# A change to a kernel

A Trainium2 kernel in raw Bass. Each change is traced through the code before it is run; then its result is given, and at the end why.

## The inputs

From the reference program:

~~~python
kernel_name = 'mk_adj_resnorm_d2_adj_256_8a5bd3'
~~~

The reference program's inputs, by name, type and shape:

~~~text
x: float32 [8, 2048, 256]
adj: int32 [2048, 2048]
L0_gnn_Wq: float32 [256, 256]
L0_gnn_bq: float32 [256]
L0_gnn_Wk: float32 [256, 256]
L0_gnn_bk: float32 [256]
L0_gnn_Wv: float32 [256, 256]
L0_gnn_bv: float32 [256]
L0_gnn_Wo: float32 [256, 256]
L0_gnn_bo: float32 [256]
L0_gnn_gamma: float32 [256]
L0_gnn_beta: float32 [256]
L1_gnn_W: float32 [256, 256]
L1_gnn_a: float32 [512, 1]
~~~

## The kernel

This version passes the check below. Parts that the changes do not touch are left out, as marked.

~~~python
from contextlib import ExitStack
import concourse.bass as bass
from concourse import mybir
ALU = mybir.AluOpType
ACT = mybir.ActivationFunctionType
F32 = mybir.dt.float32
F32R = mybir.dt.float32r
BF16 = mybir.dt.bfloat16
I32 = mybir.dt.int32
I8 = mybir.dt.int8
P = 128
HEADS = 4
CLIP = 10.0
EPS = 1e-5
ALPHA = 0.2
BIG = 1.0e38
CW = 512
RING = 8
LAG = 4
SEG = 256
def layer0(nc, x, xT, adjT, wqT, wkT, wvT, woT, bq, bk, bv, bo, gamma, beta, x1):
    B, N, F = x.shape
    KB = F // P
    DH = F // HEADS
    PAIRS = HEADS // 2
    JB = N // P
    NC = N // CW
    T = CW // P
    ROUNDS = NC * PAIRS
# ... lines 30 to 63 stand in the diff
        def sem(name):
            return ctx.enter_context(nc.semaphore(name))
        clip_hi = sb("clip_hi", [P, JB, N], I8)
        x_cols = sb("x_cols", [P, KB, N])
        k_split = sb("k_split", [P, HEADS, N], F32R)
        v_rows = sb("v_rows", [P, JB, F])
        q_hi = sb("q_hi", [P, 2, HEADS, CW], F32R)
        q_lo = sb("q_lo", [P, 2, HEADS, CW], F32R)
        probs = sb("probs", [P, RING, 2, CW])
        psums = sb("psums", [P, 2, 2, CW])
        inv_den = sb("inv_den", [P, 2, CW])
        seg_ctx = sb("seg_ctx", [P, 2, CW])
        ctx_t = sb("ctx_t", [P, 2, PAIRS, CW])
        x_rows = sb("x_rows", [P, 2, T, F])
        res = sb("res", [P, 2, T, F])
        wq = sb("wq", [P, KB, F])
        wk = sb("wk", [P, KB, F])
        wv = sb("wv", [P, KB, F])
        wo = sb("wo", [P, KB, F])
        bq_c = sb("bq_c", [P, PAIRS])
        bk_c = sb("bk_c", [P, PAIRS])
        bv_r = sb("bv_r", [P, F])
        bo_r = sb("bo_r", [P, F])
        gamma_r = sb("gamma_r", [P, F])
        beta_r = sb("beta_r", [P, F])
        ones = sb("ones", [P, HALF])
        bn = sb("bn", [P, 2, T, 6])
# ... lines 91 to 96 left out
        sc_ps = ctx.enter_context(nc.psum_tensor("sc_ps", [P, 2, 2, CW], F32))
        ctx_ps = ctx.enter_context(nc.psum_tensor("ctx_ps", [P, 2, CW], F32))
        den_ps = ctx.enter_context(nc.psum_tensor("den_ps", [P, CW], F32))
        prj_ps = ctx.enter_context(nc.psum_tensor("prj_ps", [P, CW], F32))
        s_w = sem("weights_loaded")
        s_adj = [sem(f"adj_loaded{i}") for i in range(4)]
        s_flag = sem("adj_flagged")
        s_ones = sem("ones_set")
        s_xT = sem("x_cols_loaded")
        s_x = [sem("x_rows_loaded0"), sem("x_rows_loaded1")]
        s_xfree = sem("x_rows_used")
        s_fill = sem("slot_filled")
        s_read = sem("slot_read")
        s_khi = sem("k_hi_ready")
        s_klo = sem("k_lo_ready")
        s_v = sem("v_ready")
        s_prj = sem("prj_filled")
        s_prjfree = sem("prj_read")
        s_qhi = sem("q_hi_ready")
        s_qlo = sem("q_lo_ready")
        s_exp = sem("probs_ready")
        s_pv = sem("context_added")
        s_pool = sem("segment_summed")
        s_den = sem("den_ready")
        s_ln = sem("den_logged")
        s_inv = sem("den_inverted")
        s_norm = sem("segment_normed")
        s_acc = sem("segment_added")
        s_xb = sem("x_plus_bo")
        s_xbeta = sem("x_plus_beta")
        s_bn = [sem("stats_1"), sem("stats_2")]
        s_ag = [sem("mean_var_1"), sem("mean_var_2")]
        s_ve = [sem("var_eps_1"), sem("var_eps_2")]
        s_pw = [sem("rstd_1"), sem("rstd_2")]
        s_rs = [sem("nmr_1"), sem("nmr_2")]
        s_n = [sem("normed_1"), sem("normed_2")]
        s_gam = sem("times_gamma")
        s_z = sem("plus_x")
        s_x1 = [sem("x1_stored0"), sem("x1_stored1")]
        def head_rows(hh):
            return slice(HALF * hh, HALF * hh + HALF)
        stage = probs[:, :, :, :].rearrange("p (s a) h i -> p s (a h i)", s=4).bitcast(I32)
        adj_v = adjT.rearrange("(q a p) (c i) -> c q p a i", p=P, a=4, i=CW)
        block = ctx.enter_context(nc.Block())
        @block.sync
        def _(sp):
            for w, d in ((wk, wkT), (wv, wvT), (wq, wqT), (wo, woT)):
                sp.dma_start(w[:, :, :], d.rearrange("(k p) o -> p k o", p=P)).then_inc(s_w, 16)
            sp.dma_start(x_cols[:, :, :], xT[0].rearrange("(k p) n -> p k n", p=P)).then_inc(s_xT, 16)
            for i in range(NC * 4):
                if i >= 4:
                    sp.wait_ge(s_flag, 2 * (i - 3))
# ... lines 149 to 179 stand in the diff
            pool.memset(minus_half[:, :], -0.5).then_inc(s_ones, 1)
            pool.wait_ge(s_ones, 2)
# ... lines 182 to 219 stand in the diff
                act.dma_start(t[:, :], d.partition_broadcast(P)).then_inc(s_w, 16)
            with nc.allow_non_contiguous_dma(reason="256 biases, once"):
                act.dma_start(bq_c[:, :], bq.rearrange("(k p) -> p k", p=P)).then_inc(s_w, 16)
# ... lines 223 to 275 stand in the diff
                    norm(b, NC - 2, t, 1)
# ... lines 277 to 282 stand in the diff
            pe.sem_inc(s_den, 2)
# ... lines 284 to 381 stand in the diff
            dve.sem_inc(s_prjfree, 1)
            dve.sem_inc(s_norm, 2)
# ... lines 384 to 546 stand in the diff
                offset(b, c - 1, 1)
                add_beta(b, c, 0)
                add_beta(b, c, 1)
# ... lines 550 to 557 stand in the diff
                    times_gamma(b, c, half)
# ... lines 559 to 567 stand in the diff
    JB = N // P
    NC = N // CW
    T = CW // P
    STEPS = NC * JB
    ERING = 8
    AHEAD = 3
    OUT_BANKS = 6
    TU, SU, WU = KB * NC, NC, JB
    USES = TU + SU + WU
    use_at = {u + 2 if u < TU + SU else 14 + (u - TU - SU) * 27 // JB: u for u in range(USES)}
    TAKEN = 4
    assert len(use_at) == USES and max(use_at) + TAKEN < STEPS - AHEAD
    assert NC * T == JB and B % 2 == 0 and B >= 4
    LATE = 3
    def max_at(j):
        return 21 + j * 27 // JB
    ROWS_AT = (53, 55, 57, 59)
    def count(b, per, n=0):
        i, s = b
        return i * (2 * per) + (s * per + n)
    def of_batch(d, b):
        i, s = b
        return d.rearrange("(i s) n f -> i s n f", s=2)[i + s // 2, s % 2]
    def following(b):
        return b[0], b[1] + 1
    def chunk_before(b, c):
        return (b, c - 1) if c else ((b[0], b[1] - 1), NC - 1)
    def run(engine, steps, prologue, tail):
        prologue()
        steps((0, 0), [0], False, True)
        with engine.Fori(0, B // 2 - 1) as i:
# ... lines 599 to 606 left out
    with ExitStack() as ctx:
        def sb(name, shape, dt=F32):
            return ctx.enter_context(nc.sbuf_tensor(name, shape, dt))
        def sem(name):
            return ctx.enter_context(nc.semaphore(name))
        mask = sb("mask", [P, JB, N], BF16)
        x_in = sb("x_in", [P, JB, F])
        x_cols = sb("x1_cols", [P, KB, N])
# ... lines 615 to 631 left out
        bn = sb("bn1", [P, T, 6])
# ... lines 633 to 640 left out
        stage = e[:, :, :].rearrange("p (s a) i -> p s (a i)", s=2).bitcast(I32)
        prep_ps = ctx.enter_context(nc.psum_tensor("prep_ps", [P, 2, CW], F32))
        out_ps = ctx.enter_context(nc.psum_tensor("out_ps", [P, OUT_BANKS, CW], F32))
        s_w = sem("b_weights_loaded")
        s_adj = [sem(f"b_adj_loaded{i}") for i in range(2)]
# ... lines 646 to 649 left out
        s_x = sem("x1_loaded")
# ... lines 651 to 670 left out
        s_bn = sem("b_stats")
        s_ag = sem("b_mean_var")
        s_ve = sem("b_var_eps")
        s_pw = sem("b_rstd")
        s_rs = sem("b_nmr")
# ... lines 676 to 717 left out
            def tail(b):
                store_chunk(b, NC - 1)
                for s in s_st:
                    sp.wait_ge(s, 16 + 16 * B * NC // 2)
# ... lines 722 to 745 left out
            def inverse_deviation(b, c):
                pool.wait_ge(s_ve, count(b, NC, c + 1))
                pool.tensor_tensor(rstd[:, :], var_eps[:, :], minus_half[:, :], ALU.pow).then_inc(s_pw, 1)
            def prologue():
                for j in range(JB):
                    if j % 4 == 0:
                        pool.wait_ge(s_mask, NC * (j // 4 + 1))
                    diag = mask[:, j, j * P:(j + 1) * P]
                    pool.affine_select(out=diag, in_=diag, compare_op=ALU.not_equal, fill=0.0,
                                       base=0, pattern=[[-1, P]], channel_multiplier=1).then_inc(s_diag, 1)
                reduce((0, 0))
# ... lines 757 to 763 left out
            def tail(b):
                residual(b, NC - 1)
                inverse_deviation(b, NC - 1)
# ... lines 767 to 814 left out
            def prologue():
                for u in range(USES):
                    take((0, 0), u)
                for n in range(AHEAD):
                    low_side((0, 0), n)
# ... lines 820 to 839 left out
            def tail(b):
                scale_h(b, NC - 1)
                exp_h(b, NC - 1)
                for t in range(T):
                    norm_h(b, NC - 1, t)
# ... lines 845 to 873 left out
            def prologue():
                for u in range(USES):
                    prepare((0, 0), u)
# ... lines 877 to 952 left out
            def invert(b, c):
                dve.wait_ge(s_mm, count(b, STEPS, ERING + (c + 1) * JB))
                for t in BANK_ORDER:
                    dve.reciprocal(rden[:, c % 2, t:t + 1], out_ps[:, bank(c, t), F:F + 1]).then_inc(s_rd, 1)
# ... lines 957 to 960 left out
            def stats(b, c, t):
                dve.wait_ge(s_r, count(b, NC, c + 1))
                dve.bn_stats(bn[:, t, :], h[:, c % 2, t, :]).then_inc(s_bn, 1)
            def variance(b, c):
                dve.wait_ge(s_bn, count(b, NC * T, T * (c + 1)))
                dve.memset(tick[:, :], 0.0)
                for t in range(T):
                    dve.bn_aggr(mv[:, t, :], bn[:, t, :]).then_inc(s_ag, 1)
                dve.wait_ge(s_ag, count(b, NC * T, T * (c + 1)))
                dve.tensor_scalar(var_eps[:, :], mv[:, :, 1], EPS, None, ALU.add).then_inc(s_ve, 1)
            def offset(b, c):
                dve.wait_ge(s_pw, count(b, NC, c + 1))
                dve.scalar_tensor_tensor(out=nmr[:, :], in0=mv[:, :, 0], scalar=-1.0, in1=rstd[:, :],
                                         op0=ALU.mult, op1=ALU.mult).then_inc(s_rs, 1)
# ... lines 975 to 1030 left out
            def tail(b):
                c = NC - 1
                invert(b, c)
                elu(b, c)
                for t in range(T):
                    stats(b, c, t)
                variance(b, c)
                offset(b, c)
            run(dve, steps, prologue, tail)
def build(nc, x, xT, adjT, wqT, wkT, wvT, woT, bq, bk, bv, bo, gamma, beta, W, a, out):
    x1 = nc.dram_tensor("x1", tuple(x.shape), F32, kind="Internal").ap()
# ... lines 1042 to 1065 left out
~~~

## The check

Each version is built for the chip and then run in the instruction-level simulator with its race detector on. The run must end, and the outputs must be finite and agree with the reference within bounds. A version can fail by a data race, a semaphore race, a deadlock, NaN or inf, wrong values, a read of memory that it has not written, or a refusal by the build. The simulator fills memory that was never written with NaN and refuses most reads of bytes that still belong to an earlier tile. The race detector takes semaphore waits and drains, with what follows from them, as order. Queue order serves between TensorE's matmuls and transposes, except in the row-tile case below; on another engine it does not order a compute instruction's write after an earlier compute instruction's read, whatever the distance. It also counts as data races, when nothing orders them, two engines on one PSUM bank and 32-partition quadrant, reads included; two matmuls from different row tiles of one tiling mode into one bank and quadrant; and two Pool instructions in which different Q7 cores both read or both write the same 16 partitions, the cores being counted from each operand's start partition. A wait on an engine's compute instruction covers its earlier compute instructions. Most reads of SBUF or PSUM bytes last written under another tensor's name are refused, padding included.

## Change 1, to the kernel above

~~~diff
--- before.py
+++ after.py
@@ -30,34 +30,48 @@
     STEPS = ROUNDS * JB
     HALF = P // 2
     LIM = CLIP * DH ** 0.5
-    KU = NC
-    VU = JB // T
-    USES = KU + VU + STEPS
     SJ = SEG // P
     SEGS = STEPS // SJ
     RSEGS = JB // SJ
     D_AT, I_AT, M_AT, A_AT = 5, 5, 7, 3
-    assert SJ == 2
-    PRJ = PAIRS * NC + T * NC
-    q_use, wo_use, count = {}, {}, 0
-    for p in range(PAIRS):
-        q_use[0, p] = count
-        count += 1
-    for c in range(NC):
+    VU = JB // 2
+    V_AHEAD = VU - 3
+    assert SJ == 2 and NC == 4 and JB == 16 and B >= 2
+    uses = {(0, 0): ("v", 5), (0, 1): ("k", 0, 1), (0, 3): ("v", 6), (0, 4): ("k", 1, 1), (0, 6): ("v", 7),
+            (0, 7): ("k", 2, 1), (0, 9): ("k", 3, 1), (1, 0): ("q", 1, 0), (1, 6): ("q", 1, 1)}
+    for c in range(1, NC):
         if c + 1 < NC:
-            q_use[c + 1, 0] = count
-            count += 1
-        if c >= 1:
-            for t in range(T):
-                wo_use[c - 1, t] = count
-                count += 1
-        if c + 1 < NC:
-            q_use[c + 1, 1] = count
-            count += 1
-    for t in range(T):
-        wo_use[NC - 1, t] = count
-        count += 1
-    assert count == PRJ
+            uses.update({(PAIRS * c + p, 0): ("q", c + 1, p) for p in range(PAIRS)})
+    uses.update({(PAIRS * c, 11 + t): ("o", t) for c in range(NC) for t in range(T)})
+    NEXT = {(6, 0): ("q", 0, 0), (6, 6): ("q", 0, 1), (7, 0): ("k", 0, 0), (7, 2): ("k", 1, 0),
+            (7, 4): ("k", 2, 0), (7, 6): ("k", 3, 0), (7, 7): ("v", 0), (7, 9): ("v", 1), (7, 11): ("v", 2),
+            (7, 13): ("v", 3), (7, 15): ("v", 4)}
+    order = sorted([*uses, *NEXT])
+    PRJ = len(order)
+    FIRST = len(NEXT)
+    LAST = B * PRJ
+    def count(b, per, n=0):
+        i, s = b
+        return i * per + (s * per + n)
+    def batch_of(d, b):
+        return d[b[0] + b[1]] if b[1] else d[b[0]]
+    def following(b):
+        return b[0], b[1] + 1
+    def back(b, n, per):
+        return (b, n) if n >= 0 else ((b[0], b[1] - 1), n + per)
+    def use_number(b, at, more):
+        skipped = 0 if more else sum(other < at for other in NEXT)
+        return count(b, PRJ, FIRST + order.index(at) - skipped)
+    def run(engine, prologue, chunk, tail):
+        prologue()
+        for c in range(2):
+            chunk((0, 0), c, c, True)
+        with engine.Fori(0, B - 1) as i:
+            for s, c in ((0, 2), (0, 3), (1, 0), (1, 1)):
+                chunk((i, s), c, 2, True)
+        for c in (2, 3):
+            chunk((B - 1, 0), c, 2, False)
+        tail((B - 1, 0))
     with ExitStack() as ctx:
         def sb(name, shape, dt=F32):
             return ctx.enter_context(nc.sbuf_tensor(name, shape, dt))
@@ -149,31 +163,27 @@
                 sp.dma_start(stage[:, i % 4, :].rearrange("p (a i) -> p a i", a=4),
                              adj_v[i // 4, i % 4]).then_inc(s_adj[i % 4], 16)
             def load_rows(b, c):
-                sp.wait_ge(s_xfree, b * NC + c + 1)
-                sp.dma_start(x_rows[:, c % 2, :, :], x[b, c * CW:(c + 1) * CW, :]
+                sp.wait_ge(s_xfree, count(b, NC, c + 1))
+                sp.dma_start(x_rows[:, c % 2, :, :], batch_of(x, b)[c * CW:(c + 1) * CW, :]
                              .rearrange("(t p) f -> p t f", p=P)).then_inc(s_x[c % 2], 16)
             def store_x1(b, c):
-                sp.wait_ge(s_n[1], (b * NC + c) * T + T)
-                sp.dma_start(x1[b, c * CW:(c + 1) * CW, :].rearrange("(t p) f -> p t f", p=P),
+                sp.wait_ge(s_n[1], count(b, NC * T, (c + 1) * T))
+                sp.dma_start(batch_of(x1, b)[c * CW:(c + 1) * CW, :].rearrange("(t p) f -> p t f", p=P),
                              res[:, c % 2, :, :]).then_inc(s_x1[c % 2], 16)
-            def batch(b, last):
-                load_rows(b, 0)
-                load_rows(b, 1)
-                load_rows(b, 2)
-                store_x1(b, 0)
-                load_rows(b, 3)
-                if not last:
-                    sp.wait_ge(s_prj, b * PRJ + q_use[NC - 1, 1] + 1)
-                    sp.dma_start(x_cols[:, :, :], xT[b + 1].rearrange("(k p) n -> p k n", p=P))\
-                      .then_inc(s_xT, 16)
-                store_x1(b, 1)
-                store_x1(b, 2)
-                store_x1(b, 3)
-            with sp.Fori(0, B - 1) as b:
-                batch(b, False)
-            batch(B - 1, True)
-            for s in s_x1:
-                sp.wait_ge(s, 16 + 16 * B * NC // 2)
+            def chunk(b, c, prev, more):
+                if prev == 2:
+                    store_x1(*back(b, c - 2, NC))
+                load_rows(b, c)
+                if c == 2 and more:
+                    sp.wait_ge(s_prj, use_number(b, (5, 0), more) + 1)
+                    sp.dma_start(x_cols[:, :, :], batch_of(xT, following(b))
+                                 .rearrange("(k p) n -> p k n", p=P)).then_inc(s_xT, 16)
+            def tail(b):
+                store_x1(b, NC - 2)
+                store_x1(b, NC - 1)
+                for s in s_x1:
+                    sp.wait_ge(s, 16 + 16 * B * NC // 2)
+            run(sp, lambda: None, chunk, tail)
         @block.gpsimd
         def _(pool):
             pool.memset(ones[:, :], 1.0).then_inc(s_ones, 1)
@@ -182,38 +192,40 @@
             pool.sem_inc(s_acc, 2)
             pool.sem_inc(s_pool, RING // SJ)
             def inverse_deviation(b, c, which):
-                pool.wait_ge(s_ve[which], b * NC + c + 1)
+                pool.wait_ge(s_ve[which], count(b, NC, c + 1))
                 pool.tensor_tensor(rstd[:, which, :], var_eps[:, which, :], minus_half[:, :], ALU.pow)\
                     .then_inc(s_pw[which], 1)
             def add_segment(b, q):
                 r, k = divmod(q, RSEGS)
                 c, p = divmod(r, PAIRS)
-                pool.wait_ge(s_norm, 2 + b * SEGS + q + 1)
-                pool.wait_ge(s_acc, 2 + b * SEGS + q)
+                pool.wait_ge(s_norm, count(b, SEGS, 2 + q + 1))
+                pool.wait_ge(s_acc, count(b, SEGS, 2 + q))
                 if k == 0:
                     pool.sem_inc(s_acc, 1)
                     return
                 pool.tensor_tensor(ctx_t[:, c % 2, p, :], ctx_t[:, c % 2, p, :], seg_ctx[:, q % 2, :],
                                    ALU.add).then_inc(s_acc, 1)
-            with pool.Fori(0, B) as b:
-                for q in range(SEGS):
-                    r, k = divmod(q, RSEGS)
-                    c, p = divmod(r, PAIRS)
-                    pool.wait_ge(s_den, b * SEGS + q + 1)
-                    pool.wait_ge(s_exp, b * STEPS + SJ * (q + 1))
-                    pool.tensor_tensor(psums[:, q % 2, :, :], probs[:, (SJ * q) % RING, :, :],
-                                       probs[:, (SJ * q + 1) % RING, :, :], ALU.add).then_inc(s_pool, 1)
-                    if q >= A_AT:
-                        add_segment(b, q - A_AT)
-                    if k == 1 and p == 1 and c >= 1:
-                        inverse_deviation(b, c - 1, 0)
-                    if k == 1 and p == 0 and c >= 2:
-                        inverse_deviation(b, c - 2, 1)
+            def chunk(b, c, prev, more):
+                for p in range(PAIRS):
+                    for k in range(RSEGS):
+                        q = (PAIRS * c + p) * RSEGS + k
+                        pool.wait_ge(s_den, count(b, SEGS, q + 1))
+                        pool.wait_ge(s_exp, count(b, STEPS, SJ * (q + 1)))
+                        pool.tensor_tensor(psums[:, q % 2, :, :], probs[:, (SJ * q) % RING, :, :],
+                                           probs[:, (SJ * q + 1) % RING, :, :], ALU.add).then_inc(s_pool, 1)
+                        if prev or q >= A_AT:
+                            add_segment(*back(b, q - A_AT, SEGS))
+                        if k == 1 and p == 1 and prev:
+                            inverse_deviation(*back(b, c - 1, NC), 0)
+                        if k == 1 and p == 0 and prev == 2:
+                            inverse_deviation(*back(b, c - 2, NC), 1)
+            def tail(b):
                 inverse_deviation(b, NC - 2, 1)
                 for q in range(SEGS - A_AT, SEGS):
                     add_segment(b, q)
                 inverse_deviation(b, NC - 1, 0)
                 inverse_deviation(b, NC - 1, 1)
+            run(pool, lambda: None, chunk, tail)
         @block.scalar
         def _(act):
             for t, d in ((bv_r, bv), (bo_r, bo), (gamma_r, gamma), (beta_r, beta)):
@@ -223,53 +235,66 @@
                 act.dma_start(bk_c[:, :], bk.rearrange("(k p) -> p k", p=P)).then_inc(s_w, 16)
             act.preload_act_table_set("natural_log_exp_and_others")
             act.wait_ge(s_w, 160)
-            def split_q_hi(b, c, p, k):
+            def k_hi(c, p):
+                for hh in range(2):
+                    r = head_rows(hh)
+                    act.activation(k_split[r, 2 * p + hh, c * CW:(c + 1) * CW], prj_ps[r, :], ACT.Identity,
+                                   bias=bk_c[r, p:p + 1]).then_inc(s_khi, 1)
+            def q_hi_part(c, p, k):
                 hh, d = ((0, 0), (0, 1), (1, 1), (1, 0))[k]
-                if k == 0:
-                    act.wait_ge(s_prj, b * PRJ + q_use[c, p] + 1)
                 r = head_rows(hh)
                 act.activation(q_hi[head_rows(d), c % 2, 2 * p + hh, :], prj_ps[r, :], ACT.Identity,
                                bias=bq_c[r, p:p + 1]).then_inc(s_qhi, 1)
             def norm(b, c, t, which):
                 if t == 0:
-                    act.wait_ge(s_rs[which], b * NC + c + 1)
+                    act.wait_ge(s_rs[which], count(b, NC, c + 1))
                     if which == 1:
-                        act.wait_ge(s_z, 2 * (b * NC + c) + 2)
+                        act.wait_ge(s_z, count(b, 2 * NC, 2 * c + 2))
                 act.activation(res[:, c % 2, t, :], res[:, c % 2, t, :], ACT.Identity,
                                scale=rstd[:, which, t:t + 1], bias=nmr[:, which, t:t + 1])\
                    .then_inc(s_n[which], 1)
             def invert(b, q):
-                act.wait_ge(s_den, 2 + b * SEGS + q + 1)
-                act.wait_ge(s_norm, b * SEGS + q + 1)
+                act.wait_ge(s_den, count(b, SEGS, 2 + q + 1))
+                act.wait_ge(s_norm, count(b, SEGS, q + 1))
                 act.activation(inv_den[:, q % 2, :], den_ps[:, :], ACT.Ln).then_inc(s_ln, 1)
-                act.wait_ge(s_ln, 1 + b * SEGS + q + 1)
+                act.wait_ge(s_ln, count(b, SEGS, 1 + q + 1))
                 act.activation(inv_den[:, q % 2, :], inv_den[:, q % 2, :], ACT.Exp, scale=-1.0)\
                    .then_inc(s_inv, 1)
-            with act.Fori(0, B) as b:
-                for c in range(NC):
-                    u = c
-                    act.wait_ge(s_fill, b * USES + u + 1)
-                    for h in range(HEADS):
-                        r = head_rows(h % 2)
-                        act.activation(k_split[r, h, c * CW:(c + 1) * CW], sc_ps[r, u % 2, h // 2, :],
-                                       ACT.Identity, bias=bk_c[r, h // 2:h // 2 + 1]).then_inc(s_khi, 1)
-                for p in range(PAIRS):
-                    for k in range(4):
-                        split_q_hi(b, 0, p, k)
-                for n in range(STEPS):
-                    r, j = divmod(n, JB)
-                    c, p = divmod(r, PAIRS)
-                    act.wait_ge(s_read, 2 + b * USES + KU + VU + n + 1)
-                    act.activation(probs[:, n % RING, :, :], probs[:, n % RING, :, :], ACT.Exp,
-                                   scale=DH ** -0.5).then_inc(s_exp, 1)
-                    if n >= I_AT and (n - I_AT) % SJ == 0:
-                        invert(b, (n - I_AT) // SJ)
-                    if c + 1 < NC and j <= 3:
-                        split_q_hi(b, c + 1, p, j)
-                    if c >= 1 and p == 1 and j in (4, 5, 7, 8):
-                        norm(b, c - 1, (4, 5, 7, 8).index(j), 0)
-                    if c >= 2 and p == 0 and j in (4, 5, 7, 8):
-                        norm(b, c - 2, (4, 5, 7, 8).index(j), 1)
+            def prologue():
+                for u, at in enumerate(NEXT):
+                    kind, *which = NEXT[at]
+                    act.wait_ge(s_prj, u + 1)
+                    if kind == "k":
+                        k_hi(*which)
+                    if kind == "q":
+                        for k in range(4):
+                            q_hi_part(*which, k)
+            def chunk(b, c, prev, more):
+                for r in (PAIRS * c, PAIRS * c + 1):
+                    for j in range(JB):
+                        p, n = r % PAIRS, r * JB + j
+                        act.wait_ge(s_read, count(b, STEPS, 2 + n + 1))
+                        act.activation(probs[:, n % RING, :, :], probs[:, n % RING, :, :], ACT.Exp,
+                                       scale=DH ** -0.5).then_inc(s_exp, 1)
+                        if (prev or n >= I_AT) and (n - I_AT) % SJ == 0:
+                            at, m = back(b, n - I_AT, STEPS)
+                            invert(at, m // SJ)
+                        for later in range(2):
+                            at = (r, j - later)
+                            if at in uses or more and at in NEXT:
+                                kind, *which = uses[at] if at in uses else NEXT[at]
+                                if kind in "kq" and later == 0:
+                                    act.wait_ge(s_prj, use_number(b, at, more) + 1)
+                                if kind == "k" and later == 0:
+                                    k_hi(*which)
+                                if kind == "q":
+                                    q_hi_part(*which, 2 * later)
+                                    q_hi_part(*which, 2 * later + 1)
+                        if prev and p == 1 and j in (4, 5, 7, 8):
+                            norm(*back(b, c - 1, NC), (4, 5, 7, 8).index(j), 0)
+                        if prev == 2 and p == 0 and j in (4, 5, 7, 8):
+                            norm(*back(b, c - 2, NC), (4, 5, 7, 8).index(j), 1)
+            def tail(b):
                 for q in range((STEPS - I_AT + 1) // SJ, SEGS):
                     invert(b, q)
                 for t in range(T):
@@ -277,6 +302,7 @@
                 for which in range(2):
                     for t in range(T):
                         norm(b, NC - 1, t, which)
+            run(act, prologue, chunk, tail)
         @block.tensor
         def _(pe):
             pe.sem_inc(s_pv, RING)
@@ -284,98 +310,107 @@
             pe.sem_inc(s_ln, 1)
             pe.wait_ge(s_w, 160)
             pe.wait_ge(s_ones, 1)
-            def project_q(b, c, p):
-                u = q_use[c, p]
-                pe.wait_ge(s_prjfree, b * PRJ + u + 1)
-                for k in range(KB):
-                    last = pe.matmul(prj_ps[:, :], wq[:, k, p * P:(p + 1) * P],
-                                     x_cols[:, k, c * CW:(c + 1) * CW], start=(k == 0), stop=(k == KB - 1))
-                last.then_inc(s_prj, 1)
-            def project_out(b, c, t):
-                u = wo_use[c, t]
-                pe.wait_ge(s_prjfree, b * PRJ + u + 1)
-                if t == 0:
-                    pe.wait_ge(s_acc, 2 + b * SEGS + PAIRS * RSEGS * (c + 1))
-                for k in range(KB):
-                    last = pe.matmul(prj_ps[:, 0:F], ctx_t[:, c % 2, k, t * P:(t + 1) * P], wo[:, k, :],
-                                     start=(k == 0), stop=(k == KB - 1))
+            def project(b, kind, which, number):
+                pe.wait_ge(s_prjfree, number + 1)
+                if kind == "k":
+                    c, p = which
+                    for k in range(KB):
+                        last = pe.matmul(prj_ps[:, :], wk[:, k, p * P:(p + 1) * P],
+                                         x_cols[:, k, c * CW:(c + 1) * CW], start=(k == 0), stop=(k == KB - 1))
+                if kind == "q":
+                    c, p = which
+                    for k in range(KB):
+                        last = pe.matmul(prj_ps[:, :], wq[:, k, p * P:(p + 1) * P],
+                                         x_cols[:, k, c * CW:(c + 1) * CW], start=(k == 0), stop=(k == KB - 1))
+                if kind == "v":
+                    g, = which
+                    for t in range(2):
+                        for k in range(KB):
+                            last = pe.matmul(prj_ps[:, t * F:(t + 1) * F],
+                                             x_cols[:, k, (2 * g + t) * P:(2 * g + t + 1) * P], wv[:, k, :],
+                                             start=(k == 0), stop=(k == KB - 1))
+                if kind == "o":
+                    (at, c), t = b, which[0]
+                    if t == 0:
+                        pe.wait_ge(s_acc, count(at, SEGS, 2 + PAIRS * RSEGS * (c + 1)))
+                    for k in range(KB):
+                        last = pe.matmul(prj_ps[:, 0:F], ctx_t[:, c % 2, k, t * P:(t + 1) * P], wo[:, k, :],
+                                         start=(k == 0), stop=(k == KB - 1))
                 last.then_inc(s_prj, 1)
             def scores(b, n):
                 r, j = divmod(n, JB)
                 c, p = divmod(r, PAIRS)
-                u = KU + VU + n
                 if j == 0:
-                    pe.wait_ge(s_qlo, b * 8 * NC + 8 * c + 4 * (p + 1))
-                    pe.wait_ge(s_qhi, b * 8 * NC + 8 * c + 4 * (p + 1))
-                pe.wait_ge(s_read, b * USES + u + 1)
+                    pe.wait_ge(s_qlo, count(b, 8 * NC, 8 * c + 4 * (p + 1)))
+                    pe.wait_ge(s_qhi, count(b, 8 * NC, 8 * c + 4 * (p + 1)))
+                    if c == 0:
+                        pe.wait_ge(s_khi, count(b, 4 * NC, 2 * NC * (p + 1)))
+                        pe.wait_ge(s_klo, count(b, 4 * NC, 2 * NC * (p + 1)))
+                pe.wait_ge(s_read, count(b, STEPS, n + 1))
                 for hh in range(2):
                     h = 2 * p + hh
                     lhs = k_split[:, h, j * P:(j + 1) * P]
-                    pe.matmul(sc_ps[:, u % 2, hh, :], lhs, q_hi[:, c % 2, h, :], start=True, stop=False)
-                    last = pe.matmul(sc_ps[:, u % 2, hh, :], lhs, q_lo[:, c % 2, h, :],
+                    pe.matmul(sc_ps[:, n % 2, hh, :], lhs, q_hi[:, c % 2, h, :], start=True, stop=False)
+                    last = pe.matmul(sc_ps[:, n % 2, hh, :], lhs, q_lo[:, c % 2, h, :],
                                      start=False, stop=True)
                 last.then_inc(s_fill, 1)
             def context(b, n):
                 r, j = divmod(n, JB)
                 p, q = r % PAIRS, n // SJ
+                if r == 0 and j % 2 == 0:
+                    pe.wait_ge(s_v, count(b, VU, j // 2 + 1))
                 if n % SJ == 0:
-                    pe.wait_ge(s_norm, b * SEGS + q + 1)
-                pe.wait_ge(s_exp, b * STEPS + n + 1)
+                    pe.wait_ge(s_norm, count(b, SEGS, q + 1))
+                pe.wait_ge(s_exp, count(b, STEPS, n + 1))
                 for hh in range(2):
                     h = 2 * p + hh
                     last = pe.matmul(ctx_ps[head_rows(hh), q % 2, :], v_rows[:, j, h * DH:(h + 1) * DH],
                                      probs[:, n % RING, hh, :], start=(n % SJ == 0), stop=(n % SJ == SJ - 1))
                 last.then_inc(s_pv, 1)
             def denominator(b, q):
-                pe.wait_ge(s_pool, RING // SJ + b * SEGS + q + 1)
-                pe.wait_ge(s_ln, b * SEGS + q + 1)
+                pe.wait_ge(s_pool, count(b, SEGS, RING // SJ + q + 1))
+                pe.wait_ge(s_ln, count(b, SEGS, q + 1))
                 for hh in range(2):
                     last = pe.matmul(den_ps[head_rows(hh), :], ones[:, :], psums[:, q % 2, hh, :],
                                      start=True, stop=True)
                 last.then_inc(s_den, 1)
-            with pe.Fori(0, B) as b:
-                pe.wait_ge(s_xT, 16 * b + 16)
-                for c in range(NC):
-                    u = c
-                    pe.wait_ge(s_read, b * USES + u + 1)
-                    for p in range(PAIRS):
-                        for k in range(KB):
-                            last = pe.matmul(sc_ps[:, u % 2, p, :], wk[:, k, p * P:(p + 1) * P],
-                                             x_cols[:, k, c * CW:(c + 1) * CW],
-                                             start=(k == 0), stop=(k == KB - 1))
-                    last.then_inc(s_fill, 1)
-                for g in range(VU):
-                    u = KU + g
-                    pe.wait_ge(s_read, b * USES + u + 1)
-                    v_ps = sc_ps[:, u % 2, :, :].rearrange("p h (t f) -> p (h t) f", f=F)
-                    for t in range(T):
-                        for k in range(KB):
-                            last = pe.matmul(v_ps[:, t, :], x_cols[:, k, (g * T + t) * P:(g * T + t + 1) * P],
-                                             wv[:, k, :], start=(k == 0), stop=(k == KB - 1))
-                    last.then_inc(s_fill, 1)
-                for p in range(PAIRS):
-                    project_q(b, 0, p)
-                pe.wait_ge(s_khi, 4 * NC * (b + 1))
-                pe.wait_ge(s_klo, 4 * NC * (b + 1))
-                pe.wait_ge(s_v, VU * (b + 1))
-                for n in range(STEPS):
-                    r, j = divmod(n, JB)
-                    c, p = divmod(r, PAIRS)
-                    scores(b, n)
-                    if n >= LAG:
-                        context(b, n - LAG)
-                    if c + 1 < NC and j == 0:
-                        project_q(b, c + 1, p)
-                    if n >= D_AT and (n - D_AT) % SJ == 0:
-                        denominator(b, (n - D_AT) // SJ)
-                    if c >= 1 and p == 0 and 11 <= j <= 14:
-                        project_out(b, c - 1, j - 11)
+            def prologue():
+                pe.wait_ge(s_xT, 16)
+                for u, at in enumerate(NEXT):
+                    kind, *which = NEXT[at]
+                    project(None, kind, which, u)
+            def chunk(b, c, prev, more):
+                for r in (PAIRS * c, PAIRS * c + 1):
+                    for j in range(JB):
+                        n = r * JB + j
+                        scores(b, n)
+                        if prev or n >= LAG:
+                            context(*back(b, n - LAG, STEPS))
+                        if (prev or n >= D_AT) and (n - D_AT) % SJ == 0:
+                            at, m = back(b, n - D_AT, STEPS)
+                            denominator(at, m // SJ)
+                        at = (r, j)
+                        if at in NEXT and more:
+                            kind, *which = NEXT[at]
+                            if at == (6, 0):
+                                pe.wait_ge(s_xT, count(b, 16, 32))
+                            project(b, kind, which, use_number(b, at, more))
+                        if at in uses:
+                            kind, *which = uses[at]
+                            if kind != "o":
+                                project(b, kind, which, use_number(b, at, more))
+                            elif prev:
+                                project(back(b, c - 1, NC), kind, which, use_number(b, at, more))
+                            elif which[0] == 0:
+                                pe.sem_inc(s_prj, T)
+            def tail(b):
                 for n in range(STEPS - LAG, STEPS):
                     context(b, n)
                 for q in range((STEPS - D_AT + 1) // SJ, SEGS):
                     denominator(b, q)
                 for t in range(T):
-                    project_out(b, NC - 1, t)
+                    project((b, NC - 1), "o", (t,), LAST + t)
+            run(pe, prologue, chunk, tail)
         @block.vector
         def _(dve):
             dve.sem_inc(s_read, 2)
@@ -384,163 +419,169 @@
             dve.sem_inc(s_xfree, 2)
             for s in s_x1:
                 dve.sem_inc(s, 16)
-            for i in range(NC * 4):
-                c, q = divmod(i, 4)
-                dve.wait_ge(s_adj[i % 4], 16 * (i // 4 + 1))
-                piece = stage[:, i % 4, :]
-                dve.tensor_scalar(piece, piece, 0, int(2 * LIM), ALU.not_equal, ALU.mult).then_inc(s_flag, 1)
-                dve.wait_ge(s_flag, 2 * i + 1)
-                dve.tensor_scalar(clip_hi[:, 4 * q:4 * q + 4, c * CW:(c + 1) * CW],
-                                  piece.rearrange("p (a i) -> p a i", a=4), -LIM, None, ALU.add)\
-                   .then_inc(s_flag, 1)
-            dve.wait_ge(s_flag, 2 * NC * 4)
-            dve.wait_ge(s_w, 160)
-            def split_q_lo(b, c, p, k):
+            def k_lo(b, c, p):
+                dve.wait_ge(s_khi, count(b, 4 * NC, 2 * NC * p + 2 * (c + 1)))
+                for hh in range(2):
+                    r, o, h = head_rows(hh), head_rows(1 - hh), 2 * p + hh
+                    dve.scalar_tensor_tensor(
+                        out=k_split[o, h, c * CW:(c + 1) * CW], in0=prj_ps[r, :], scalar=bk_c[r, p:p + 1],
+                        in1=k_split[r, h, c * CW:(c + 1) * CW].bitcast(F32),
+                        op0=ALU.add, op1=ALU.subtract).then_inc(s_klo, 1)
+                dve.wait_ge(s_klo, count(b, 4 * NC, 2 * NC * p + 2 * (c + 1)))
+                dve.sem_inc(s_prjfree, 1)
+            def q_lo_part(b, c, p, k):
                 hh, d = ((0, 0), (0, 1), (1, 1), (1, 0))[k]
                 r = head_rows(hh)
                 if k == 0:
-                    dve.wait_ge(s_qhi, b * 8 * NC + 8 * c + 4 * (p + 1))
+                    dve.wait_ge(s_qhi, count(b, 8 * NC, 8 * c + 4 * (p + 1)))
                 dve.scalar_tensor_tensor(out=q_lo[head_rows(d), c % 2, 2 * p + hh, :], in0=prj_ps[r, :],
                                          scalar=bq_c[r, p:p + 1],
                                          in1=q_hi[r, c % 2, 2 * p + hh, :].bitcast(F32),
                                          op0=ALU.add, op1=ALU.subtract).then_inc(s_qlo, 1)
                 if k == 3:
-                    dve.wait_ge(s_qlo, b * 8 * NC + 8 * c + 4 * (p + 1))
+                    dve.wait_ge(s_qlo, count(b, 8 * NC, 8 * c + 4 * (p + 1)))
                     dve.sem_inc(s_prjfree, 1)
+            def take_v(b, g, number):
+                dve.wait_ge(s_prj, number + 1)
+                dve.tensor_tensor(v_rows[:, 2 * g:2 * g + 2, :],
+                                  prj_ps[:, :].rearrange("p (t f) -> p t f", f=F),
+                                  bv_r[:, None, :].broadcast_to([P, 2, F]), ALU.add).then_inc(s_v, 1)
+                dve.wait_ge(s_v, count(b, VU, g + 1))
+                dve.sem_inc(s_prjfree, 1)
             def normalise(b, q):
                 r, k = divmod(q, RSEGS)
                 c, p = divmod(r, PAIRS)
-                dve.wait_ge(s_inv, b * SEGS + q + 1)
-                dve.wait_ge(s_pv, RING + b * STEPS + SJ * (q + 1))
+                dve.wait_ge(s_inv, count(b, SEGS, q + 1))
+                dve.wait_ge(s_pv, count(b, STEPS, RING + SJ * (q + 1)))
                 if k == 0:
                     to = ctx_t[:, c % 2, p, :]
                 else:
-                    dve.wait_ge(s_acc, b * SEGS + q + 1)
+                    dve.wait_ge(s_acc, count(b, SEGS, q + 1))
                     to = seg_ctx[:, q % 2, :]
                 dve.tensor_tensor(to, ctx_ps[:, q % 2, :], inv_den[:, q % 2, :], ALU.mult).then_inc(s_norm, 1)
             def add_bo(b, c, half):
-                g = b * NC + c
                 two = slice(2 * half, 2 * half + 2)
                 if half == 0:
-                    dve.wait_ge(s_x[c % 2], 16 * (b * (NC // 2) + c // 2 + 1))
-                    dve.wait_ge(s_x1[c % 2], 16 * (b * (NC // 2) + c // 2 + 1))
+                    dve.wait_ge(s_x[c % 2], count(b, 16 * (NC // 2), 16 * (c // 2 + 1)))
+                    dve.wait_ge(s_x1[c % 2], count(b, 16 * (NC // 2), 16 * (c // 2 + 1)))
                 dve.tensor_tensor(res[:, c % 2, two, :], x_rows[:, c % 2, two, :],
                                   bo_r[:, None, :].broadcast_to([P, 2, F]), ALU.add).then_inc(s_xb, 1)
             def add_beta(b, c, half):
-                g = b * NC + c
                 two = slice(2 * half, 2 * half + 2)
-                dve.wait_ge(s_xb, 2 * g + 2)
+                dve.wait_ge(s_xb, count(b, 2 * NC, 2 * c + 2))
                 dve.tensor_tensor(x_rows[:, c % 2, two, :], x_rows[:, c % 2, two, :],
                                   beta_r[:, None, :].broadcast_to([P, 2, F]), ALU.add).then_inc(s_xbeta, 1)
-            def add_projection(b, c, t):
-                u = b * PRJ + wo_use[c, t]
-                dve.wait_ge(s_prj, u + 1)
-                dve.wait_ge(s_xb, 2 * (b * NC + c) + 2)
+            def add_projection(b, c, t, number):
+                dve.wait_ge(s_prj, number + 1)
+                dve.wait_ge(s_xb, count(b, 2 * NC, 2 * c + 2))
                 dve.tensor_tensor(res[:, c % 2, t, :], prj_ps[:, 0:F], res[:, c % 2, t, :], ALU.add)\
                    .then_inc(s_prjfree, 1)
-            def stats(b, c, t, which):
-                g = b * NC + c
-                if which == 0:
-                    dve.wait_ge(s_prjfree, 1 + b * PRJ + wo_use[c, t] + 1)
-                else:
-                    dve.wait_ge(s_z, 2 * g + 1 + t // 2)
-                dve.bn_stats(bn[:, which, t, :], res[:, c % 2, t, :]).then_inc(s_bn[which], 1)
-            def aggregate(b, c, which):
-                dve.wait_ge(s_bn[which], T * (b * NC + c + 1))
+                dve.wait_ge(s_prjfree, 1 + number + 1)
+                dve.bn_stats(bn[:, 0, t, :], res[:, c % 2, t, :]).then_inc(s_bn[0], 1)
+            def stats(b, c, t):
+                dve.wait_ge(s_z, count(b, 2 * NC, 2 * c + 1 + t // 2))
+                dve.bn_stats(bn[:, 1, t, :], res[:, c % 2, t, :]).then_inc(s_bn[1], 1)
+            def variance(b, c, which):
+                dve.wait_ge(s_bn[which], count(b, NC * T, T * (c + 1)))
                 dve.memset(tick[:, :], 0.0)
                 for t in range(T):
                     dve.bn_aggr(mv[:, which, t, :], bn[:, which, t, :]).then_inc(s_ag[which], 1)
-            def variance(b, c, which):
-                g = b * NC + c
-                aggregate(b, c, which)
-                dve.wait_ge(s_ag[which], T * g + T)
+                dve.wait_ge(s_ag[which], count(b, NC * T, T * (c + 1)))
                 dve.tensor_scalar(var_eps[:, which, :], mv[:, which, :, 1], EPS, None, ALU.add)\
                    .then_inc(s_ve[which], 1)
             def offset(b, c, which):
-                dve.wait_ge(s_pw[which], b * NC + c + 1)
+                dve.wait_ge(s_pw[which], count(b, NC, c + 1))
                 dve.scalar_tensor_tensor(out=nmr[:, which, :], in0=mv[:, which, :, 0], scalar=-1.0,
                                          in1=rstd[:, which, :], op0=ALU.mult, op1=ALU.mult)\
                    .then_inc(s_rs[which], 1)
             def times_gamma(b, c, half):
-                g = b * NC + c
                 two = slice(2 * half, 2 * half + 2)
-                dve.wait_ge(s_n[0], T * g + 2 * (half + 1))
+                dve.wait_ge(s_n[0], count(b, NC * T, T * c + 2 * (half + 1)))
                 dve.tensor_tensor(res[:, c % 2, two, :], res[:, c % 2, two, :],
                                   gamma_r[:, None, :].broadcast_to([P, 2, F]), ALU.mult).then_inc(s_gam, 1)
             def add_x(b, c, half):
-                g = b * NC + c
                 two = slice(2 * half, 2 * half + 2)
-                dve.wait_ge(s_gam, 2 * g + 1 + half)
-                dve.wait_ge(s_xbeta, 2 * g + 1 + half)
+                dve.wait_ge(s_gam, count(b, 2 * NC, 2 * c + 1 + half))
+                dve.wait_ge(s_xbeta, count(b, 2 * NC, 2 * c + 1 + half))
                 dve.tensor_tensor(res[:, c % 2, two, :], res[:, c % 2, two, :],
                                   x_rows[:, c % 2, two, :], ALU.add).then_inc(s_z, 1)
                 if half == 1:
-                    dve.wait_ge(s_z, 2 * g + 2)
+                    dve.wait_ge(s_z, count(b, 2 * NC, 2 * c + 2))
                     dve.sem_inc(s_xfree, 1)
-            with dve.Fori(0, B) as b:
-                for c in range(NC):
-                    u = c
-                    for h in range(HEADS):
-                        r, o = head_rows(h % 2), head_rows(1 - h % 2)
-                        dve.wait_ge(s_khi, b * 4 * NC + 4 * c + h + 1)
+            def prologue():
+                dve.wait_ge(s_w, 160)
+                for u, at in enumerate(NEXT):
+                    kind, *which = NEXT[at]
+                    if kind == "k":
+                        k_lo((0, 0), *which)
+                    if kind == "q":
+                        for k in range(4):
+                            q_lo_part((0, 0), *which, k)
+                    if kind == "v":
+                        take_v((0, 0), *which, u)
+                for i in range(NC * 4):
+                    c, q = divmod(i, 4)
+                    dve.wait_ge(s_adj[i % 4], 16 * (i // 4 + 1))
+                    piece = stage[:, i % 4, :]
+                    dve.tensor_scalar(piece, piece, 0, int(2 * LIM), ALU.not_equal, ALU.mult).then_inc(s_flag, 1)
+                    dve.wait_ge(s_flag, 2 * i + 1)
+                    dve.tensor_scalar(clip_hi[:, 4 * q:4 * q + 4, c * CW:(c + 1) * CW],
+                                      piece.rearrange("p (a i) -> p a i", a=4), -LIM, None, ALU.add)\
+                       .then_inc(s_flag, 1)
+                dve.wait_ge(s_flag, 2 * NC * 4)
+            def chunk(b, c, prev, more):
+                for r in (PAIRS * c, PAIRS * c + 1):
+                    for j in range(JB):
+                        p, n = r % PAIRS, r * JB + j
+                        dve.wait_ge(s_fill, count(b, STEPS, n + 1))
+                        dve.wait_ge(s_pv, count(b, STEPS, n + 1))
+                        if n % SJ == 0:
+                            dve.wait_ge(s_pool, count(b, SEGS, n // SJ + 1))
                         dve.scalar_tensor_tensor(
-                            out=k_split[o, h, c * CW:(c + 1) * CW], in0=sc_ps[r, u % 2, h // 2, :],
-                            scalar=bk_c[r, h // 2:h // 2 + 1],
-                            in1=k_split[r, h, c * CW:(c + 1) * CW].bitcast(F32),
-                            op0=ALU.add, op1=ALU.subtract).then_inc(s_klo, 1)
-                    dve.wait_ge(s_klo, b * 4 * NC + 4 * c + 4)
-                    dve.sem_inc(s_read, 1)
-                for g in range(VU):
-                    u = KU + g
-                    dve.wait_ge(s_fill, b * USES + u + 1)
-                    dve.tensor_tensor(v_rows[:, T * g:T * g + T, :],
-                                      sc_ps[:, u % 2, :, :].rearrange("p h (t f) -> p (h t) f", f=F),
-                                      bv_r[:, None, :].broadcast_to([P, T, F]), ALU.add).then_inc(s_v, 1)
-                    dve.wait_ge(s_v, b * VU + g + 1)
-                    dve.sem_inc(s_read, 1)
-                for p in range(PAIRS):
-                    for k in range(4):
-                        split_q_lo(b, 0, p, k)
-                for n in range(STEPS):
-                    r, j = divmod(n, JB)
-                    c, p = divmod(r, PAIRS)
-                    u = KU + VU + n
-                    dve.wait_ge(s_fill, b * USES + u + 1)
-                    dve.wait_ge(s_pv, b * STEPS + n + 1)
-                    if n % SJ == 0:
-                        dve.wait_ge(s_pool, b * SEGS + n // SJ + 1)
-                    dve.scalar_tensor_tensor(
-                        out=probs[:, n % RING, :, :], in0=sc_ps[:, u % 2, :, :], scalar=-LIM,
-                        in1=clip_hi[:, j, c * CW:(c + 1) * CW][:, None, :].broadcast_to([P, 2, CW]),
-                        op0=ALU.max, op1=ALU.min).then_inc(s_read, 1)
-                    if n >= M_AT and (n - M_AT) % SJ == 0:
-                        normalise(b, (n - M_AT) // SJ)
-                    if c + 1 < NC and j in (4, 5):
-                        split_q_lo(b, c + 1, p, 2 * (j - 4))
-                        split_q_lo(b, c + 1, p, 2 * (j - 4) + 1)
-                    if c >= 1 and p == 0:
-                        if j in (0, 1):
-                            add_bo(b, c - 1, j)
-                        if j == 3 and c >= 2:
-                            offset(b, c - 2, 1)
-                        if 12 <= j <= 15:
-                            add_projection(b, c - 1, j - 12)
-                            stats(b, c - 1, j - 12, 0)
-                        if j == 15:
-                            variance(b, c - 1, 0)
-                    if c >= 1 and p == 1:
-                        if j in (0, 1):
-                            add_beta(b, c - 1, j)
-                        if j == 3:
-                            offset(b, c - 1, 0)
-                        if j in (12, 13):
-                            times_gamma(b, c - 1, j - 12)
-                        if j in (13, 14):
-                            add_x(b, c - 1, j - 13)
-                        if j == 15:
-                            for t in range(T):
-                                stats(b, c - 1, t, 1)
-                            variance(b, c - 1, 1)
+                            out=probs[:, n % RING, :, :], in0=sc_ps[:, n % 2, :, :], scalar=-LIM,
+                            in1=clip_hi[:, j, c * CW:(c + 1) * CW][:, None, :].broadcast_to([P, 2, CW]),
+                            op0=ALU.max, op1=ALU.min).then_inc(s_read, 1)
+                        if (prev or n >= M_AT) and (n - M_AT) % SJ == 0:
+                            at, m = back(b, n - M_AT, STEPS)
+                            normalise(at, m // SJ)
+                        for later in range(4):
+                            at = (r, j - later)
+                            if at in uses or more and at in NEXT:
+                                kind, *which = uses[at] if at in uses else NEXT[at]
+                                of = b if at in uses and uses[at][0] in "kvq" else following(b)
+                                if kind == "v" and later == 0:
+                                    take_v(of, *which, use_number(b, at, more))
+                                if kind == "k" and later == 1:
+                                    k_lo(of, *which)
+                                if kind == "q" and later >= 2:
+                                    q_lo_part(of, *which, 2 * (later - 2))
+                                    q_lo_part(of, *which, 2 * (later - 2) + 1)
+                        before = back(b, c - 1, NC)
+                        if prev and p == 0:
+                            if j in (0, 1):
+                                add_bo(*before, j)
+                            if j == 3 and prev == 2:
+                                offset(*back(b, c - 2, NC), 1)
+                            if 12 <= j <= 15:
+                                add_projection(*before, j - 12, use_number(b, (r, j - 1), more))
+                            if j == 15:
+                                variance(*before, 0)
+                        if not prev and (r, j) == (0, 12):
+                            dve.sem_inc(s_prjfree, T)
+                        if prev and p == 1:
+                            if j in (0, 1):
+                                add_beta(*before, j)
+                            if j == 3:
+                                offset(*before, 0)
+                            if j in (12, 13):
+                                times_gamma(*before, j - 12)
+                            if j in (13, 14):
+                                add_x(*before, j - 13)
+                            if j == 15:
+                                for t in range(T):
+                                    stats(*before, t)
+                                variance(*before, 1)
+            def tail(b):
                 c = NC - 1
                 add_bo(b, c, 0)
                 add_bo(b, c, 1)
@@ -550,8 +591,7 @@
                 for q in range((STEPS - M_AT + 1) // SJ, SEGS):
                     normalise(b, q)
                 for t in range(T):
-                    add_projection(b, c, t)
-                    stats(b, c, t, 0)
+                    add_projection(b, c, t, LAST + t)
                 variance(b, c, 0)
                 offset(b, c, 0)
                 for half in range(2):
@@ -559,9 +599,10 @@
                 for half in range(2):
                     add_x(b, c, half)
                 for t in range(T):
-                    stats(b, c, t, 1)
+                    stats(b, c, t)
                 variance(b, c, 1)
                 offset(b, c, 1)
+            run(dve, prologue, chunk, tail)
 def layer1(nc, x1, adjT, W, a, out):
     B, N, F = x1.shape
     KB = F // P
~~~

### Trace

1. The hunks, in order.
   - Layer 0 tables: `uses`, `NEXT`, `order`, `use_number`, `back` and `run` replace `q_use`/`wo_use`. All projections go through the single bank `prj_ps`.
   - SP: `load_rows`, `store_x1` and the next `x_cols` load become a software pipeline across batches (`s_xfree`, `s_n`, `s_prj`, `s_xT`).
   - Pool: segment sums and `inverse_deviation` carry over batches (`s_den`, `s_exp`, `s_norm`, `s_acc`).
   - ACT: `k_hi` and `q_hi_part` read `prj_ps`; `k_split`, `q_hi`, `s_khi`, `s_qhi`.
   - PE: `project` for k, q, v and o; `s_prj`, `s_prjfree`; new `pe.sem_inc(s_prj, T)`.
   - DVE: `k_lo`, `q_lo_part` and `take_v` read `prj_ps`; `k_split`, `q_lo`, `v_rows`; new `dve.sem_inc(s_prjfree, T)`; the adjacency work moves behind the projections.

2. Use numbers. `uses` holds 9 listed entries, 4 more q entries and 16 o entries, 29 in all. `NEXT` holds 11, so `PRJ` = 40 and `FIRST` = 11. The prologue takes numbers 0 to 10. Batch 0 starts at 11 and batch 1 at 51. The last batch skips its `NEXT` entries, so the total is 11 + 40(B-1) + 29 = 40B = `LAST`. The tail's `LAST + t` agrees. In the last batch `(6, 11)` subtracts 2, for `(6, 0)` and `(6, 6)`. The numbering closes.

3. Could the `x_cols` load overwrite a live read? The last read in a batch is q(3,1) at `(5, 0)`. SP waits `use_number(b, (5, 0), more) + 1` before the DMA, and PE at `(6, 0)` waits `count(b, 16, 32)`, which is 32 in batch 0: two DMAs of 16. Both directions are ordered.

4. Does `k_split` for the next batch overwrite scores operands? Pair 0 is rewritten from `(7, 0)` on. Round 7 reads heads 2 and 3, and round 6 was issued before the projection whose `s_prj` ACT waits on. Pair 1 is rewritten in round 0, which reads heads 0 and 1. Scores at c = 0 wait for `s_khi` and `s_klo` at 8 and then 16 per batch, matching 4 chunks × 2 per pair. This closes. Similarly, `context` in round 0 waits `s_v` ≥ j/2 + 1, and groups 5, 6 and 7 arrive at steps 0, 3 and 6, before context step 10 at n = 14.

5. SP order. In chunk 2, SP stores chunk 0 (normed in round 4), loads rows 2 (`s_xfree` 3, from round 3), then loads xT. Nothing in those waits needs round 6, so PE's xT wait is not a cycle. Rows 3 follow the store of chunk 1 in round 6, and are first needed in the next batch's round 0.

6. `prj_ps` hand-over, first trips. PE waits `s_prjfree, number + 1`. DVE opens it with 1, so use u needs exactly u earlier releases. At n = 0 PE projects v5 and DVE takes it in step 0. At `(0, 1)` PE projects k. ACT reads it at step 1 and DVE's `k_lo` releases it at step 2 (`later == 1`). The v at `(0, 3)` then finds it free. `(0, 4)` is released at step 5, before `(0, 6)`. `(0, 7)` is released at step 8, before `(0, 9)`. These trips run through.

7. Skipped o uses in batch 0. PE does `pe.sem_inc(s_prj, T)` at n = 11, and DVE does `dve.sem_inc(s_prjfree, T)` at step 12. Use `(1, 0)` has number 22 and needs `s_prjfree` 23 = 1 + 11 + 7 + 4. The counts close.
   Is the PE increment ordered after the matmul increment of `(0, 9)`, number 17? Between them PE waits `s_read` ≥ 12 (DVE step 9), `s_v` ≥ 4, `s_norm` ≥ 4, `s_exp` ≥ 8, `s_pool` ≥ 8 and `s_ln` ≥ 4. The last covers the Ln of segment 2, and so denominator 2, issued at n = 9 just before the projection. None of these covers project `(0, 9)`. The Trainium skill's page "PSUM — Partial Sum Buffer" states that a sequencer-only increment can fire while an earlier matmul is still in flight. ACT's wait for `s_prj` ≥ 18 could therefore be met by the +4 instead. This is a possible semaphore race, depending on how `sem_inc` is issued, which the printed lines do not show.

8. `prj_ps` hand-over in round 7. The `NEXT` entries are `(7, 4)` k, `(7, 6)` k and then `(7, 7)` v, only one step apart. Could this adjacent pair block? In sorted order round 0 holds 11 entries, round 1 brings 13, round 2 brings 18, round 3 brings 19, round 4 brings 24, round 5 brings 25 and round 6 brings 31. So `(7, 6)` has index 34, number 45 in batch 0; `(7, 7)` has index 35, number 46.
   - PE at `(7, 7)` runs `pe.wait_ge(s_prjfree, number + 1)`, so it needs 47. With uses 0 to 44 released the value is 1 + 45 = 46. The 47th count comes from `k_lo` of use 45.
   - DVE reaches j = 7 in round 7, n = 119. Its main operation needs scores 119, which PE issued before the projection. `normalise` takes segment 56, whose ACT inversion is at n = 117.
   - Then `for later in range(4)` starts with `later` = 0 and `at` = `(7, 7)`, kind v. `take_v` executes `dve.wait_ge(s_prj, number + 1)`, so it needs 47.
   - `s_prj` stands at 46: uses 0 to 45, the four skipped ones included through the `sem_inc`. The 47th is PE's projection `(7, 7)`.
   - `k_lo` for `(7, 6)` is called only at `later` = 1, the next trip of the same Python loop, so it lies behind the blocked wait on the same queue.

9. Does any other line free it? At step 6, `later` = 0 meets the k of `(7, 6)`, but `k_lo` requires `later == 1`, so nothing is released. ACT's `k_hi` increments only `s_khi`. The +T on `s_prjfree` was spent on the four o numbers. PE waits for DVE and DVE waits for PE. The path is taken because `B >= 2` gives the `Fori` at least one trip, and its chunk `(i, 0), 3` has `more` True. The prologue avoids this because it handles `NEXT` strictly in order.

10. Weighing. The cycle at batch 0, round 7, step 7 holds on every schedule: `s_prjfree` is stuck at 46 against 47 and `s_prj` at 46 against 47. The unordered `pe.sem_inc(s_prj, T)` comes earlier in the program, but it is only a possible fault. It ranks second and would read as a semaphore race if the detector counts it. The forecast is a deadlock between PE's `project` and DVE's `take_v`.

Verdict before the run: it deadlocks (chance of passing: 3 in 100).

### Result

The version failed with a semaphore race.

~~~text
SemaphoreRace: PE (I-3296) increments semaphore 116:prj_filled from 18 to 22 and is not ordered after Activation (I-1350)'s wait for it >= 18, which can be met by PE (I-3273) (incremented it to 18) and also by this update: on hardware the wait may pass after either.
~~~

## Trying a fix

Step 7 found the race: I-3296 is `pe.sem_inc(s_prj, T)`, I-3273 the matmul of `(0, 9)`, I-1350 `k_hi`'s wait for 18. Waiting on `s_prjfree` puts the increment behind that reader. Steps 8 to 10's deadlock needs `k_lo` before `take_v`, hence the reversed `later` loop.

~~~diff
--- before.py
+++ after.py
@@ -403,4 +403,5 @@
                                 project(back(b, c - 1, NC), kind, which, use_number(b, at, more))
                             elif which[0] == 0:
+                                pe.wait_ge(s_prjfree, use_number(b, at, more) + 1)
                                 pe.sem_inc(s_prj, T)
             def tail(b):
@@ -545,5 +546,5 @@
                             at, m = back(b, n - M_AT, STEPS)
                             normalise(at, m // SJ)
-                        for later in range(4):
+                        for later in reversed(range(4)):
                             at = (r, j - later)
                             if at in uses or more and at in NEXT:
~~~

PE now waits for `s_prjfree` 19, which `k_lo` supplies at step 10, after ACT's wait for 18; PE has issued those scores, so no cycle forms. At `(7, 7)`, `k_lo` supplies 47 before `take_v` waits for `s_prj` 47. No other step pairs a `k` release with a `v`, and both counts stay as they were. The remaining risk is a later fault in the unrun cross-batch pipeline. Chance of passing: 83 in 100.

The patched version passed the check.

The run confirms that the two hunks together pass; the patched version was not run on a chip. The added wait cures the race. In batch 0, scores 12 now stand behind the release by `k_lo`. The reversed `later` loop was not run alone, and no run had shown the deadlock, so that hunk rests on the recount. The mirror `dve.sem_inc(s_prjfree, T)` needs no mending. The releases before it are bare `sem_inc`s in DVE's own queue, each behind a wait for the work that it reports, so the +T comes after all the increments that an earlier wait on `s_prjfree` counts.

## Why change 1 failed

The message reports an increment that is not ordered after a wait which it could also meet. The deciding rule is that such an increment must be ordered after that wait, or after the increments which the wait counted. Before the change each use was a real projection: its `s_prj` increment rode on a matmul behind a wait on `s_prjfree`, so behind the readers of the previous use.

A chip is exposed too. The Trainium skill's page "PSUM — Partial Sum Buffer" says that a sequencer-only semaphore operation can fire while an earlier matmul is in flight. The value could then go from 17 to 21, and ACT could read `prj_ps` before use 17 is complete.

The trace in hindsight. Step 7 found the pair, the value and the +4, then went wrong in closing: "This is a possible semaphore race, depending on how `sem_inc` is issued". It asked only whether the increment follows the matmul. It also had to ask whether the increment follows ACT's wait. Either order would do, and the waits it listed supply neither.

Step 10 then ranked the race second as "only a possible fault". A missing order does not depend on the schedule, and this one stands at round 0, step 11, well before round 7.

The deadlock of steps 8 and 9 recounts correctly, as a second fault of the failing version. It was never seen in a run, since the race came first. The patched version lacks it: at step 7 of round 7 the reversed loop runs `k_lo` for `(7, 6)` before `take_v` for `(7, 7)`.

To carry over. When a bare `sem_inc` stands in for skipped uses of a counting semaphore, check that it is ordered after every other engine's wait for an earlier count, or after the completed increments which that wait counts; being issued later than a matmul or other compute instruction that carries them is not enough. Rank such a missing order by where it stands in the program.
